# A change to a kernel

A Trainium2 kernel in raw Bass. Each change is traced through the code before it is run; then its result is given, and at the end why.

## The kernel

This version passes the check below. Parts that the changes do not touch are left out, as marked.

~~~python
from contextlib import ExitStack
# ... lines 2 to 7 stand in the diff
AX_X = mybir.AxisListType.X
P = 128
N, D = 3125, 256
T = -(-N // P)
NP = T * P
E = 50000
C = 392
NREL, NBASES = 8, 4
KS = 416
X, TOPK = 8, 2
H0 = 682
HH = H0 // 2
HC = 114
NHC = -(-H0 // HC)
CM = TOPK * T
KM = 56
EPS = 1e-5
# ... lines 25 to 36 stand in the diff
    rel_table = nc.dram_tensor("rel_table", [NP * NREL, D], F32)
    x_table = nc.dram_tensor("x_table", [NP, D], F32)
    h_table = nc.dram_tensor("h_table", [NP, D], F32)
    sorted_edges = [nc.dram_tensor(f"sorted_edges{l}", [P * KS, 1], I32) for l in range(2)]
    tok_in = nc.dram_tensor("tok_in", [KM * P, D], F32)
    tok_out = nc.dram_tensor("tok_out", [KM * P, D], F32)
    with ExitStack() as ctx:
        def sb(name, shape, dt=F32):
            return ctx.enter_context(nc.sbuf_tensor(name, shape, dt))
        def sem(name):
            return ctx.enter_context(nc.semaphore(name))
        x = sb("x", [P, T, D])
        hn = sb("hn", [P, T, D])
        consts = sb("consts", [P, 3 * P])
        ident, below, lane = (consts[:, i * P:(i + 1) * P] for i in range(3))
        ones = sb("ones", [P, P])
# ... lines 53 to 59 stand in the diff
        gidx = sb("gidx", [P, KS], I32)
        lists = sb("lists", [P, 2 * KS], I32)
        packed, gloc_i = lists[:, 0:KS], lists[:, KS:2 * KS]
        lg = lists[:, 0:4 * T * X].bitcast(F32).rearrange("p (i t e) -> p i t e", i=4, t=T)
        gloc = sb("gloc", [P, KS])
        sort_work = sb("sort_work", [P, 2 * X * CM])
        bucket = sort_work[:, 0:2 * C].rearrange("p (l c) -> p l c", l=2)
        msort = sort_work[:, :].rearrange("p (i e c) -> p i e c", i=2, e=X)
        place = sb("place", [P, 2, C], I32)
        load = sb("load", [P, 2, C], I32)
        block_of = sb("block_of", [1, 2, KS // BPW], I32)
        expert_of = sb("expert_of", [1, KM], I32)
# ... lines 72 to 78 left out
        cnt = sb("cnt", [P, 4, T])
        cnt_i = sb("cnt_i", [P, T], I32)
        hT = sb("hT", [P, 2, 2, P])
        gates = sb("gates", [P, TOPK, T])
        tops = sb("tops", [P, 2, T])
        choice = sb("choice", [P, TOPK, T])
        rank = sb("rank", [P, CM])
        tplace = sb("tplace", [P, 2, CM], I32)
        deg = sb("deg", [P, 2, T])
        ARENA = 4 * X * H0 + (NHC - 1) * X * D
        arena = sb("arena", [P, ARENA])
        def at(off, *shape, dt=F32, parts=P):
# ... lines 91 to 96 stand in the diff
                v = v.bitcast(dt)
            names = "abc"[:len(shape)]
# ... lines 99 to 113 stand in the diff
        hot = [at(o + 2 * GB * D, 2 * GB, P)]
        w2a = at(o, NHC - 1, X * D)
        acc0 = hn
        hnf = hn[:, :, :].rearrange("p a b -> p (a b)")
        xs = hnf[:, 0:XB * D].rearrange("p (j d) -> p j d", j=XB)
        o = XB * D
        xsT = hnf[:, o:o + 512].rearrange("p (j k d) -> p j k d", j=2, k=2)
        ys = hnf[:, o + 512:o + 1024].rearrange("p (j d) -> p j d", j=2)
# ... lines 122 to 138 left out
        hot.append(hnf[:, GB * 2 * D:GB * (2 * D + 2 * P)].rearrange("p (b n) -> p b n", n=P))
        o += 2 * GB * D
        w_root, w_neigh, bias1 = at(o, 2, D), at(o + 2 * D, 2, D), at(o + 4 * D, D, parts=1)
        e1w1, e1w2 = at(CM * D, 2, X * D), at(CM * D + 2 * X * D, 2, X * D)
        e1b = at(CM * D + 4 * X * D, 2, X * D, parts=1)
        acc = [acc0[:, :, :], accx, acch]
        width = [D, D + 1, 2 * D]
        ps = ctx.enter_context(nc.psum_tensor("ps", [P, 8, 512], F32))
# ... lines 147 to 157 stand in the diff
            sem, "var_out std_out normed turned turned_in routed".split())
        w_rel_out, rel_mm, rel_copied = map(sem, "w_rel_out rel_mm rel_copied".split())
        rel_stored = [sem("rel_stored0"), sem("rel_stored1")]
        gathered = [[sem(f"gathered{l}_{b}") for b in range(2 * GB)] for l in range(3)]
        hot_out = [sem(f"hot_out{l}") for l in range(3)]
        summed = [sem(f"summed{l}") for l in range(3)]
        added = [sem(f"added{l}") for l in range(3)]
        staged_g = [sem(f"staged_g{l}") for l in range(3)]
        squared, zeroed = sem("squared"), sem("zeroed")
        w13_in, w2_in, e1_in, wl_in = map(sem, "w13_in w2_in e1_in wl_in".split())
        lgm_out, exp_out, sent = map(sem, "lgm_out exp_out sent".split())
        xs_in = [sem(f"xs_in{j}") for j in range(XB)]
        xs_turned, xsT_in, h_mm, act_out, hid_out, hid_turned, hidT_act, hidT_dve, y_mm, y_out = map(
            sem, "xs_turned xsT_in h_mm act_out hid_out hid_turned hidT_act hidT_dve y_mm y_out".split())
        ys_stored = [sem("ys_stored0"), sem("ys_stored1")]
        back = [sem(f"back{g}") for g in range(CM // BG)]
        combined, combined_all, x_stored, root_mm, root_out, mean_out, neigh_mm, pre_out, h_out, h_stored = map(
            sem, "combined combined_all x_stored root_mm root_out mean_out neigh_mm pre_out h_out h_stored".split())
        gg_out, tanh_out, graph_done, out_stored = map(sem, "gg_out tanh_out graph_done out_stored".split())
        passed = {e: sem(f"passed_{e}") for e in ("sp", "pool", "act", "dve", "pe")}
        def hold(e, eng, semaphore, value):
            if isinstance(value, int):
                if value > 0:
                    eng.wait_ge(semaphore, value)
            else:
                eng.wait_ge(semaphore, value)
                eng.sem_inc(passed[e], 1)
# ... lines 185 to 190 left out
        def rounds(eng, n, body):
            body(0)
            with eng.Fori(1, n) as i:
                body(i)
        block = ctx.enter_context(nc.Block())
        @block.sync
        def _(sp):
            full = (T - 1) * P
            for i, name in enumerate(("src", "dst", "et")):
                sp.dma_start(raw[:, i, :], a[name]).then_inc(edges_in, 16)
# ... lines 201 to 206 stand in the diff
            sp.dma_start(x[0:N - full, T - 1, :], a["x"][full:N, :]).then_inc(x_in, 16)
            for r in range(NREL):
                sp.dma_start(wc[r::NREL, :], a["w_comp"][r:r + 1, :].to_broadcast([P // NREL, NBASES])
# ... lines 210 to 215 stand in the diff
                             ).then_inc(lists_init, 16)
            sp.wait_ge(zero_set, 2)
# ... lines 218 to 237 stand in the diff
                sp.dma_start(w13[:, i, :].rearrange("p (e h) -> p e h", e=X),
# ... lines 239 to 245 stand in the diff
            sp.wait_ge(added[0], KS)
            for k in range(NHC):
                n = min(HC, H0 - k * HC)
                if k == NHC - 1:
                    sp.wait_ge(sent, 16 * CM)
                sp.dma_start(w2[k][0:n, :].rearrange("p (e d) -> p e d", e=X),
                             a["w2"][:, k * HC:k * HC + n, :].rearrange("e h d -> h e d")).then_inc(w2_in, 16)
            def slots(l):
                sp.wait_ge(sent, 16 * CM * (l + 1))
                def load(k, j):
                    sp.dma_start(xs[:, j, :], tok_in[bass.ds(k * P, P), :]).then_inc(xs_in[j], 16)
                def store(k, j):
                    hold("sp", sp, y_out, k + (l * KM + 1))
                    sp.dma_start(tok_out[bass.ds(k * P, P), :], ys[:, j % 2, :]).then_inc(ys_stored[j % 2], 16)
# ... lines 260 to 274 left out
            for table, rows, ready, past, stored in ((x_table, hn, normed, 2 * T, x_stored),
                                                     (h_table, root, h_out, 0, h_stored)):
                for t in range(0, T, TG):
                    sp.wait_ge(ready, past + t + TG)
                    sp.dma_start(table[t * P:(t + TG) * P, :].rearrange("(t p) d -> p t d", p=P),
                                 rows[:, t:t + TG, :]).then_inc(stored, 16)
            sp.wait_ge(graph_done, 1)
            for k in range(2):
                for name, w in (("e1w1", e1w1), ("e1w2", e1w2)):
                    sp.dma_start(w[:, k, :].rearrange("p (e h) -> p e h", e=X),
# ... lines 285 to 287 left out
            sp.wait_ge(combined_all, 2)
            sp.dma_start(out[0:full, :].rearrange("(t p) d -> p t d", p=P), x[:, 0:T - 1, :]).then_inc(out_stored, 16)
            sp.dma_start(out[full:N, :], x[0:N - full, T - 1, :]).then_inc(out_stored, 16)
            sp.wait_ge(out_stored, 32)
# ... lines 292 to 300 stand in the diff
                pool.wait_ge(edges_placed, l + 1)
# ... lines 302 to 308 stand in the diff
                        hold("pool", pool, staged, (i * 2 + h + 1) * 2 + base)
                        for b in range(SB):
                            pool.indirect_dma_start(
# ... lines 312 to 319 stand in the diff
                        hold("pool", pool, staged_g[l], i * 2 + (h + 1))
                        for b in range(GB):
                            pool.indirect_dma_start(
                                gath[l][h * GB + b][:, 0:D], None, table[:, :],
                                bass.IndirectOffsetOnAxis(ap=stg_g[:, h, b:b + 1], axis=0),
                            ).then_inc(gathered[l][h * GB + b], 16)
                rounds(pool, KS // GB // 2, body)
            def send_tokens(l):
                pool.wait_ge(tokens_placed, l + 1)
                for c in range(CM):
                    pool.indirect_dma_start(
                        tok_in[:, :], bass.IndirectOffsetOnAxis(ap=tplace[:, 0, c:c + 1], axis=0),
                        hn[:, c % T, :], None, bounds_check=KM * P - 1, oob_is_err=False).then_inc(sent, 16)
            def bring_back(l):
                for j in range(2):
                    pool.wait_ge(ys_stored[j], 16 * (KM // 2) * (l + 1))
                for c in range(CM):
                    pool.indirect_dma_start(
                        y_back[:, c, :], None, tok_out[:, :],
                        bass.IndirectOffsetOnAxis(ap=tplace[:, 1, c:c + 1], axis=0)).then_inc(back[c // BG], 16)
            pool.wait_ge(lists_init, 32)
            scatter_edges(0)
            pool.wait_ge(list_ready, 1)
# ... lines 343 to 345 left out
            pool.wait_ge(tok_init, 16 * KM // 8)
# ... lines 347 to 349 left out
            pool.wait_ge(list_ready, 2)
# ... lines 351 to 357 left out
        def _(act):
# ... lines 359 to 361 left out
            def turn(n, used, per=1, base=0):
                def body(t, j):
                    hold("act", act, turned, t + (n * T + 1))
                    if not isinstance(t, int) or t >= 2:
                        hold("act", act, used, (t - 1) * per + base)
                    act.copy(hT[:, j, :, :].rearrange("p k d -> p (k d)"), ps[:, 6 + j, 0:D]).then_inc(turned_in, 1)
                return body
            def rel_part(t, j):
                turn(0, rel_mm, 4)(t, j)
                hold("act", act, rel_stored[j], (t - j) * 8)
                for g in range(4):
                    hold("act", act, rel_mm, t * 4 + g + 1)
                    act.copy(rel_out[:, j, g * 512:(g + 1) * 512], ps[:, g, :]).then_inc(rel_copied, 1)
# ... lines 375 to 377 left out
            def experts(l):
                g = l * KM
                def xsT_copy(k, j):
                    hold("act", act, xs_turned, k + (g + 1))
                    hold("act", act, h_mm, k + (g - 1))
                    act.copy(xsT[:, j, :, :].rearrange("p k d -> p (k d)"), ps[:, 5, 0:D]).then_inc(xsT_in, 1)
                def slot(k, j, last=False):
# ... lines 385 to 389 left out
                    else:
                        hold("act", act, hid_turned, k + g)
                        act.activation(hid[:, 0:D], ps[:, 0, 0:D], ACT.Gelu).then_inc(hid_out, 1)
# ... lines 393 to 410 left out
            def root_part(t, j):
                turn(2, root_mm)(t, j)
                hold("act", act, root_mm, t + 1)
                act.copy(root[:, bass.ds(t, 1), :], ps[:, j:j + 1, 0:D]).then_inc(root_out, 1)
            def neigh_part(t, j):
                turn(3, neigh_mm)(t, j)
                hold("act", act, pre_out, t + 1)
                act.activation(root[:, bass.ds(t, 1), :], root[:, bass.ds(t, 1), :], ACT.Relu).then_inc(h_out, 1)
            def stage(l, first=True, rest=True):
# ... lines 420 to 423 left out
                def body(i):
                    for h in range(2):
                        if not isinstance(i, int):
                            hold("act", act, summed[l], i * (2 * GB) + (h - 1) * GB)
                        act.copy(stg_g[:, h, 0:GB], gidx[:, bass.ds((i * 2 + h) * GB, GB)]).then_inc(staged_g[l], 1)
                        if l == 2 and h == 1:
                            squares(i, 0)
                        elif l == 2 and not isinstance(i, int):
                            squares(i - 1, 1)
                n = KS // GB // 2
                if first:
                    act.wait_ge(list_ready, 1 if l == 0 else 2)
# ... lines 436 to 455 left out
            act.activation(accx[:, :, 0:D], accx[:, :, 0:D], ACT.Tanh).then_inc(tanh_out, 1)
            std(4)
            pairs(act, turn(4, routed, base=T))
            softmax_exp(2)
# ... lines 460 to 471 stand in the diff
                    if t >= 2:
                        pe.wait_ge(turned_in, n * T + t - 1)
                    for k in range(2):
                        last = pe.transpose(ps[:, 6 + t % 2, k * P:(k + 1) * P], source(t, k), ident)
                    last.then_inc(turned, 1)
# ... lines 477 to 484 left out
            def rel_tile(t, j):
                for g in range(4):
                    if t:
                        pe.wait_ge(rel_copied, 4 * (t - 1) + g + 1)
                    for k in range(2):
                        last = pe.matmul(ps[:, g, :], hT[:, j, k, :],
# ... lines 491 to 496 stand in the diff
                        last = pe.matmul(ps[:, 4, t * X:(t + 1) * X], hT[:, j, k, :], rw[:, l, k, :],
                                         start=(k == 0), stop=(k == 1))
                    last.then_inc(routed, 1)
                return use
            def root_tile(t, j):
# ... lines 502 to 505 left out
                pe.matmul(ps[:, j, 0:D], ones[0:1, :], bias1, start=False, stop=True).then_inc(root_mm, 1)
            def neigh_tile(t, j):
                if t >= 2:
                    pe.wait_ge(pre_out, t - 1)
                for k in range(2):
                    last = pe.matmul(ps[:, 2 + j, 0:D], hT[:, j, k, :], w_neigh[:, k, :], start=(k == 0), stop=(k == 1))
                last.then_inc(neigh_mm, 1)
            def edge_sums(l):
                w = width[l]
                def body(i):
                    for h in range(2):
                        hold("pe", pe, hot_out[l], i * 2 + (h + 1))
                        for b in range(h * GB, (h + 1) * GB):
                            hold("pe", pe, gathered[l][b], (i + 1) * 16)
                            if l == 2:
                                hold("pe", pe, squared, i * (2 * GB) + (b + 1))
                            k = i * (2 * GB) + b
                            if not isinstance(i, int) or k >= 8:
                                hold("pe", pe, added[l], k - 7)
                            pe.matmul(ps[:, b % 8, 0:w], hot[l][:, b, :], gath[l][b][:, 0:w],
                                      start=True, stop=True).then_inc(summed[l], 1)
                rounds(pe, KS // GB // 2, body)
            def experts(l):
                g = l * KM
                def xs_turn(k, j):
                    hold("pe", pe, xs_in[j], (k - j + XB + g) * (16 // XB))
                    hold("pe", pe, xsT_in, k + g)
                    for c in range(2):
                        last = pe.transpose(ps[:, 5, c * P:(c + 1) * P], xs[:, j, c * P:(c + 1) * P], ident)
                    last.then_inc(xs_turned, 1)
                def hidden(k, j, e):
                    hold("pe", pe, xsT_in, k + (g + 1))
                    hold("pe", pe, hid_out, k + g)
                    if l == 0:
                        for w in range(2):
                            for b in range(2):
                                for c in range(2):
                                    last = pe.matmul(ps[:, 2 * w + b, 0:HH], xsT[:, j, c, :],
                                                     w13[:, 2 * w + c, bass.ds(e * H0 + b * HH, HH)],
                                                     start=(c == 0), stop=(c == 1))
                    else:
# ... lines 547 to 549 left out
                        last = pe.matmul(ps[:, 0, 0:D], ones[0:1, :], e1b[:, 0, bass.ds(e * D, D)],
                                         start=False, stop=True)
                    last.then_inc(h_mm, 1)
                def results(k, j, e):
# ... lines 554 to 557 left out
                    if l == 0:
                        for c in range(NHC):
                            n = min(HC, H0 - c * HC)
                            last = pe.matmul(ps[:, 4, 0:D], hidT[0:n, j, c, :], w2[c][0:n, bass.ds(e * D, D)],
                                             start=(c == 0), stop=(c == NHC - 1))
                    else:
# ... lines 564 to 566 left out
                        last = pe.matmul(ps[:, 4, 0:D], ones[0:1, :], e1b[:, 1, bass.ds(e * D, D)],
                                         start=False, stop=True)
                    last.then_inc(y_mm, 1)
                def hidden_turn(k):
                    hold("pe", pe, hid_out, k + (g + 1))
                    for c in range(NHC if l == 0 else 2):
                        n = min(HC, H0 - c * HC) if l == 0 else P
                        step = HC if l == 0 else P
                        last = pe.transpose(ps[0:n, 6 + c // 4, (c % 4) * P:(c % 4 + 1) * P],
                                            hid[:, c * step:c * step + n], ident)
                    last.then_inc(hid_turned, 1)
# ... lines 578 to 593 left out
                for j in range(XB):
                    slot(j, j)
                with pe.Fori(1, KM // XB - 1) as i:
                    for j in range(XB):
                        slot(i * XB + j, j)
# ... lines 599 to 609 stand in the diff
            turned_tiles(1, hn_half, router_tile(0))
            count(3, X)
            experts(0)
            pe.wait_ge(normed, 3 * T)
            pe.wait_ge(wl_in, 48)
# ... lines 615 to 622 left out
            count(4, X)
            experts(1)
        @block.vector
        def _(dve):
            steps = [0]
            def then(ins):
# ... lines 629 to 669 stand in the diff
                for l, to in ((0, dst), (1, src)):
                    then(dve.tensor_scalar(work_i[:, 0, :], to, 7, None, ALU.logical_shift_right))
# ... lines 672 to 703 stand in the diff
                    for u in range(U):
                        t = i * U + u
                        dve.bn_stats(stats[:, bass.ds(t, 1), :].rearrange("p a b -> p (a b)"),
                                     x[:, bass.ds(t, 1), :].rearrange("p a b -> p (a b)")).then_inc(stat_out, 1)
                dve.wait_ge(stat_out, n * T)
                then(dve.tensor_tensor(mean[:, :], stats[:, :, 1], stats[:, :, 4], ALU.add))
                then(dve.tensor_tensor(rstd[:, :], stats[:, :, 1], stats[:, :, 4], ALU.subtract))
                then(dve.tensor_tensor(rstd[:, :], rstd[:, :], rstd[:, :], ALU.mult))
                then(dve.tensor_scalar(rstd[:, :], rstd[:, :], 0.25, EPS, ALU.mult, ALU.add))
                then(dve.tensor_tensor(stats[:, :, 2], stats[:, :, 2], stats[:, :, 5], ALU.add))
                then(dve.scalar_tensor_tensor(rstd[:, :], stats[:, :, 2], 1.0 / D, rstd[:, :], ALU.mult, ALU.add))
                dve.tensor_scalar(mean[:, :], mean[:, :], 0.5, None, ALU.mult).then_inc(var_out, 1)
                dve.wait_ge(std_out, n)
                then(dve.reciprocal(rstd[:, :], rstd[:, :]))
                with dve.Fori(0, T // U) as i:
                    for u in range(U):
                        t = bass.ds(i * U + u, 1)
                        dve.tensor_scalar(hn[:, t, :], x[:, t, :], mean[:, t], rstd[:, t],
# ... lines 722 to 728 stand in the diff
            def edge_sums(l):
                w, lst = width[l], min(l, 1)
                def one_hot(i, h):
                    if not isinstance(i, int):
                        hold("dve", dve, summed[l], i * (2 * GB) + (h - 1) * GB)
                    nodes = gloc[:, bass.ds((i * 2 + h) * GB, GB)]
                    dve.tensor_tensor(hot[l][:, h * GB:(h + 1) * GB, :], over_n(lane, GB), over_p(nodes, P),
                                      ALU.is_equal).then_inc(hot_out[l], 1)
                def add(i, h):
                    for b in range(h * GB, (h + 1) * GB):
# ... lines 739 to 746 left out
                        dve.tensor_tensor(to, to, ps[:, b % 8:b % 8 + 1, 0:w], ALU.add).then_inc(added[l], 1)
                def body(i):
                    one_hot(i, 0)
                    if not isinstance(i, int):
                        add(i - 1, 1)
                    one_hot(i, 1)
                    add(i, 0)
# ... lines 754 to 756 left out
                dve.wait_ge(added[l], KS)
            def route(l):
# ... lines 759 to 762 left out
                dve.tensor_tensor(flat[1], flat[0], over_p(tops[:, 0, :], X), ALU.subtract).then_inc(lgm_out, 1)
# ... lines 764 to 775 left out
                then(dve.tensor_tensor(tops[:, 1, :], gates[:, 0, :], gates[:, 1, :], ALU.add))
                if l == 0:
                    then(dve.tensor_scalar(tops[:, 1, :], tops[:, 1, :], 1e-9, None, ALU.add))
                else:
                    then(dve.tensor_scalar(tops[:, 1, :], tops[:, 1, :], 1e-12, None, ALU.max))
                then(dve.reciprocal(tops[:, 1, :], tops[:, 1, :]))
                then(dve.tensor_tensor(gates[:, :, :], gates[:, :, :], over_n(tops[:, 1, :], TOPK), ALU.mult))
                then(dve.tensor_tensor(choice[:, :, :], choice[:, :, :], over_n(beyond, TOPK), ALU.add))
# ... lines 784 to 795 stand in the diff
                def slot(k, j, first=False):
                    if l == 0:
                        hold("dve", dve, act_out, k + 1)
                        dve.tensor_tensor(hid.rearrange("p (b h) -> p b h", b=2), hid.rearrange("p (b h) -> p b h", b=2),
                                          ps[:, 2:4, 0:HH], ALU.mult).then_inc(hid_out, 1)
                    if not first:
                        result(k - 1, 1 - j)
# ... lines 803 to 808 left out
                def result(k, j):
                    hold("dve", dve, y_mm, k + (g + 1))
                    hold("dve", dve, ys_stored[j], (k - j + g) * 8)
                    dve.tensor_copy(ys[:, j, :], ps[:, 4, 0:D]).then_inc(y_out, 1)
# ... lines 813 to 818 left out
            def combine(l):
                for c in range(CM):
                    if c % BG == 0:
                        dve.wait_ge(back[c // BG], 16 * BG * (l + 1))
                    if c >= T:
                        dve.wait_ge(combined, l * CM + c - T + 1)
                    t = c % T
                    dve.scalar_tensor_tensor(x[:, t, :], y_back[:, c, :], gates[:, c // T, t:t + 1], x[:, t, :],
# ... lines 827 to 841 stand in the diff
            edge_sums(0)
            dve.wait_ge(bias_in, 16)
            then(dve.tensor_tensor(acc0[:, :, :], acc0[:, :, :], over_n(bias0[:, :], T), ALU.add))
            then(dve.scalar_tensor_tensor(x[:, :, :], acc0[:, :, :], 0.0, x[:, :, :], ALU.max, ALU.add))
# ... lines 846 to 857 left out
            dve.tensor_tensor(accx[:, :, 0:D], accx[:, :, 0:D], over_p(deg[:, 1, :], D), ALU.mult).then_inc(mean_out, 1)
            dve.wait_ge(root_out, T)
            for t in range(T):
                dve.memset(acch[:, t, :], 0.0).then_inc(zeroed, 1)
                dve.wait_ge(neigh_mm, t + 1)
                dve.tensor_tensor(root[:, t, :], root[:, t, :], ps[:, 2 + t % 2, 0:D], ALU.add).then_inc(pre_out, 1)
# ... lines 864 to 872 left out
            dve.tensor_tensor(g, g, over_p(deg[:, 1, :], D), ALU.mult).then_inc(gg_out, 1)
            dve.wait_ge(tanh_out, 1)
            then(dve.tensor_tensor(x[:, :, :], x[:, :, :], g, ALU.add))
            dve.sem_inc(graph_done, 1)
# ... lines 877 to 882 left out
def kernel(**inputs):
# ... lines 884 to 888 left out
    def edges(name, fill):
        v = np.full(P * C, fill, np.int32)
        v[:E] = inputs[name]
        return v.reshape(P, C)
    i = np.arange(P)
    tiles = np.arange(T)
    small = np.concatenate([
        np.broadcast_to(tiles, (P, T)), np.broadcast_to(np.arange(X), (P, X)), np.broadcast_to(np.arange(X) + X, (P, X)),
        np.where(tiles[None, :] * P + i[:, None] >= N, 100, 0)], 1).astype(np.float32)
    rw = np.stack([c("L0_ffn_router_w"), c("L1_ffn_router_w")])
# ... lines 899 to 905 stand in the diff
        "w1": np.ascontiguousarray(c("L0_ffn_w1").transpose(0, 2, 1)),
        "w3": np.ascontiguousarray(c("L0_ffn_w3").transpose(0, 2, 1)),
        "w2": np.ascontiguousarray(c("L0_ffn_w2").transpose(0, 2, 1)),
        "W_root": c("L1_gnn_W_root"), "W_neigh": c("L1_gnn_W_neigh"),
        "e1w1": c("L1_ffn_w1"), "e1b1": c("L1_ffn_b1").reshape(1, X * D),
        "e1w2": c("L1_ffn_w2"), "e1b2": c("L1_ffn_b2").reshape(1, X * D),
# ... lines 912 to 919 left out
~~~

## The check

Each version is built for the chip and then run in the instruction-level simulator with its race detector on. The run must end, and the outputs must be finite and agree with the reference within bounds. A version can fail by a data race, a semaphore race, a deadlock, NaN or inf, wrong values, a read of memory that it has not written, or a refusal by the build. The simulator fills memory that was never written with NaN and refuses most reads of bytes that still belong to an earlier tile.

## Change 1, to the kernel above

~~~diff
--- before.py
+++ after.py
@@ -2,6 +2,7 @@
 import concourse.bass as bass
 from concourse import mybir
 F32 = mybir.dt.float32
+F16 = mybir.dt.float16
 I32 = mybir.dt.int32
 ALU = mybir.AluOpType
 ACT = mybir.ActivationFunctionType
@@ -25,12 +26,16 @@
 SKIP = 1.0e6
 PACK = 32768
 SB = 14
+C_SCAT = (224, C)
+PB = 4
+HALF_BITS = 11
+COUNT_1, COUNT_2 = 8, 16
 GB = 8
 BPW = 4
 TG = 5
 XB = 4
 BG = 10
-assert C * P >= E and C % (2 * SB) == 0 and KS % (2 * GB) == 0 and GB % BPW == 0
+assert C * P >= E and all(c % (2 * SB) == 0 and (C - c) % (2 * PB) == 0 for c in C_SCAT) and KS % (2 * GB) == 0 and GB % BPW == 0
 assert KS >= (E + T * (P - 1)) // P and KM >= (N * TOPK + X * (P - 1)) // P and T % 2 and KM % 2 == 0
 assert T ** BPW < 1 << 24 and P * PACK + N * NREL < 1 << 24 and NP * NREL <= PACK
 def program(nc, a, out):
@@ -53,7 +58,10 @@
         small = sb("small", [P, T + 2 * X + T])
         iota_t, iota_x, iota_x8 = small[:, 0:T], small[:, T:T + X], small[:, T + X:T + 2 * X]
         beyond = small[:, T + 2 * X:2 * T + 2 * X]
-        starts = sb("starts", [1, KS])
+        starts = sb("starts", [P, KM + BPW])
+        tok_starts, word_starts = starts[0:1, 0:KM], starts[:, KM:]
+        slot_word = sb("slot_word", [P, 2, BPW])
+        slot_word_i = sb("slot_word_i", [P, 2], I32)
         bias0 = sb("bias0", [P, D])
         rw = sb("rw", [P, 2, 2, X])
         wc = sb("wc", [P, NBASES])
@@ -91,6 +99,7 @@
             n = 1
             for d in shape:
                 n *= d
+            n = n // 2 if dt == F16 else n
             assert off + n <= ARENA
             v = arena[0:parts, off:off + n]
             if dt != F32:
@@ -99,15 +108,26 @@
             if len(shape) > 1:
                 v = v.rearrange(f"p ({' '.join(names)}) -> p {' '.join(names)}", **dict(zip(names[:-1], shape)))
             return v
-        hot_sort, scan_sort = at(0, T, C), at(T * C, T, C)
-        hot_flat, scan_flat = at(0, T * C), at(T * C, T * C)
-        basis_sb = at(0, NREL, NBASES, D)
+        hot_sort, scan_sort = at(0, T, C, dt=F16), at(T * C, T, C)
+        hot_flat, scan_flat = at(0, T * C, dt=F16), at(T * C, T * C)
+        basis_sb = [at(k * T * C, NREL, NBASES, D) for k in range(2)]
         w_rel = at(2 * T * C, 2, NREL, D)
         o = 2 * T * C + 2 * NREL * D
         rel_out = at(o, 2, NREL * D)
         raw = at(o, 3, C, dt=I32)
         work_i = at(o + 3 * C, 3, C, dt=I32)
         work_f = at(o + 6 * C, 2, C)
+        o += 2 * NREL * D
+        zeros = at(o, 8 * D)
+        perm_row = at(o, 2 * PB, 2, P, dt=F16)
+        perm_col = at(o + 2 * PB * P, 2 * PB, KS, dt=F16)
+        o += 2 * PB * P + PB * KS
+        count_h = at(o, KS + P, dt=F16)
+        count_cols, count_rows = count_h[:, 0:KS], count_h[:, KS:KS + P]
+        o += (KS + P) // 2
+        CP = C - C_SCAT[0]
+        row_of, col_of, part_a, part_b = (at(o + i * CP, CP) for i in range(4))
+        part_i = at(o + 4 * CP, CP, dt=I32)
         w13 = at(0, 4, X * H0)
         o = 4 * X * H0
         gath = [[at(o + b * D, D) for b in range(2 * GB)]]
@@ -147,11 +167,12 @@
         edges_in, consts_in, x_in, wc_in, bias_in, rw_in = map(
             sem, "edges_in consts_in x_in wc_in bias_in rw_in".split())
         basis_in = [sem("basis_in0"), sem("basis_in1")]
-        basis_used, set_pool, pad_set, zero_set, lists_init, tok_init = map(
-            sem, "basis_used set_pool pad_set zero_set lists_init tok_init".split())
+        set_pool, pad_set, zero_set, lists_init, tok_init = map(
+            sem, "set_pool pad_set zero_set lists_init tok_init".split())
         dve_step, ranked, counted, edges_placed, tokens_placed = map(
             sem, "dve_step ranked counted edges_placed tokens_placed".split())
         staged, list_in, list_ready = map(sem, "staged list_in list_ready".split())
+        word_out, words_in, perm_out, permuted = map(sem, "word_out words_in perm_out permuted".split())
         scattered = [sem("scattered0"), sem("scattered1")]
         stat_out = sem("stat_out")
         var_out, std_out, normed, turned, turned_in, routed = map(
@@ -201,6 +222,7 @@
             sp.dma_start(consts[:, :], a["c_mats"]).then_inc(consts_in, 16)
             sp.dma_start(small[:, :], a["c_small"]).then_inc(consts_in, 16)
             sp.dma_start(starts[:, :], a["c_starts"]).then_inc(consts_in, 16)
+            sp.dma_start(count_h, a["c_count"]).then_inc(consts_in, 16)
             sp.wait_ge(zero_set, 1)
             sp.dma_start(x[:, 0:T - 1, :], a["x"][0:full, :].rearrange("(t p) d -> p t d", p=P)
                          ).then_inc(x_in, 16)
@@ -210,6 +232,11 @@
                              ).then_inc(wc_in, 16)
             sp.dma_start(bias0[:, :], a["bias0"].to_broadcast([P, D])).then_inc(bias_in, 16)
             sp.dma_start(rw[:, :, :, :], a["rw"]).then_inc(rw_in, 16)
+            bases = a["basis"].rearrange("(s q b) o -> q s (b o)", q=P // 4, b=NBASES)
+            for k in range(2):
+                for r in range(NREL):
+                    sp.dma_start(basis_sb[k][r::NREL, :, :, :].rearrange("p a b c -> p a (b c)"),
+                                 bases[k * P // NREL:(k + 1) * P // NREL]).then_inc(basis_in[k], 16)
             sp.wait_ge(pad_set, 2)
             for l, pad in ((0, packed), (1, gloc_i)):
                 sp.dma_start(sorted_edges[l][:, :].rearrange("(p k) o -> p (k o)", p=P), pad
@@ -218,20 +245,16 @@
             rows = 8
             tok_p = tok_in[:, :].rearrange("(p r) d -> p (r d)", p=P)
             for q in range(KM // rows):
-                sp.dma_start(tok_p[:, q * rows * D:(q + 1) * rows * D], hnf[:, 0:rows * D]).then_inc(tok_init, 16)
-            bases = a["basis"].rearrange("(s q b) o -> q s (b o)", q=P // 4, b=NBASES)
-            sp.wait_ge(edges_placed, 1)
-            for k in range(2):
-                if k:
-                    sp.wait_ge(basis_used, 1)
-                for r in range(NREL):
-                    sp.dma_start(basis_sb[r::NREL, :, :, :].rearrange("p a b c -> p a (b c)"),
-                                 bases[k * P // NREL:(k + 1) * P // NREL]).then_inc(basis_in[k], 16)
+                sp.dma_start(tok_p[:, q * rows * D:(q + 1) * rows * D], zeros[:, 0:rows * D]).then_inc(tok_init, 16)
             def store_rel(t, j):
                 hold("sp", sp, rel_copied, t * 4 + 4)
                 sp.dma_start(rel_table[bass.ds(t * (P * NREL), P * NREL), :].rearrange("(p r) d -> p (r d)", r=NREL),
                              rel_out[:, j, :]).then_inc(rel_stored[j], 16)
             pairs(sp, store_rel)
+            for l in range(2):
+                sp.wait_ge(word_out, l + 1)
+                sp.dma_start(block_of[0:1, l, :], slot_word_i[0:KS // BPW, l:l + 1]).then_inc(words_in, 16)
+            sp.wait_ge(permuted, CP)
             sp.wait_ge(edges_placed, 2)
             sp.wait_ge(rel_mm, 4 * T)
             for i, name in enumerate(("w1", "w1", "w3", "w3")):
@@ -239,7 +262,7 @@
                              a[name][:, (i % 2) * P:(i % 2 + 1) * P, :].rearrange("e c h -> c e h")).then_inc(w13_in, 16)
             def load_list(l):
                 for h in range(2):
-                    sp.wait_ge(scattered[h], 16 * (C // 2) * (l + 1))
+                    sp.wait_ge(scattered[h], 16 * sum(C_SCAT[0:l + 1]) // 2)
                 sp.dma_start(packed, sorted_edges[l][:, :].rearrange("(p k) o -> p (k o)", p=P)
                              ).then_inc(list_in, 16)
             load_list(0)
@@ -292,9 +315,9 @@
         @block.gpsimd
         def _(pool):
             pool.memset(x[:, T - 1, :], 0.0).then_inc(zero_set, 1)
-            pool.memset(hnf[:, 0:8 * D], 0.0).then_inc(zero_set, 1)
+            pool.memset(zeros, 0.0).then_inc(zero_set, 1)
             pool.memset(ones[:, :], 1.0).then_inc(set_pool, 1)
-            pool.memset(packed, P * PACK + N * NREL).then_inc(pad_set, 1)
+            pool.memset(packed, 0).then_inc(pad_set, 1)
             pool.memset(gloc_i, P * PACK + N).then_inc(pad_set, 1)
             halves = [0]
             def scatter_edges(l):
@@ -302,7 +325,7 @@
                 base = halves[0]
                 def body(i):
                     for h in range(2):
-                        hold("pool", pool, scattered[h], (i + l * (C // SB // 2)) * (16 * SB))
+                        hold("pool", pool, scattered[h], (i + base // 4) * (16 * SB))
                         at_ = bass.ds((i * 2 + h) * SB, SB)
                         pool.tensor_copy(stg_place[:, h, :], place[:, l, at_]).then_inc(staged, 1)
                         pool.tensor_copy(stg_load[:, h, :], load[:, l, at_]).then_inc(staged, 1)
@@ -312,8 +335,8 @@
                                 sorted_edges[l][:, :], bass.IndirectOffsetOnAxis(ap=stg_place[:, h, b:b + 1], axis=0),
                                 stg_load[:, h, b:b + 1], None, bounds_check=P * KS - 1, oob_is_err=False,
                             ).then_inc(scattered[h], 16)
-                rounds(pool, C // SB // 2, body)
-                halves[0] += C // SB * 2
+                rounds(pool, C_SCAT[l] // SB // 2, body)
+                halves[0] += C_SCAT[l] // SB * 2
             def gather(l, table):
                 def body(i):
                     for h in range(2):
@@ -460,12 +483,12 @@
             experts(1)
         @block.tensor
         def _(pe):
-            pe.wait_ge(consts_in, 48)
+            pe.wait_ge(consts_in, 64)
             pe.wait_ge(set_pool, 1)
             def count(n, buckets):
                 pe.wait_ge(ranked, n)
-                pe.matmul(ps[:, 7, 0:buckets], below, cnt[:, 0, 0:buckets], start=True, stop=True)
-                pe.matmul(ps[:, 7, 64:64 + buckets], ones[:, :], cnt[:, 0, 0:buckets], start=True, stop=True
+                pe.matmul(ps[:, 4, 416:416 + buckets], below, cnt[:, 0, 0:buckets], start=True, stop=True)
+                pe.matmul(ps[:, 4, 464:464 + buckets], ones[:, :], cnt[:, 0, 0:buckets], start=True, stop=True
                           ).then_inc(counted, 1)
             def turned_tiles(n, source, use):
                 def turn(t):
@@ -491,6 +514,21 @@
                                          w_rel[:, k, 2 * g:2 * g + 2, :].rearrange("p a b -> p (a b)"),
                                          start=(k == 0), stop=(k == 1))
                     last.then_inc(rel_mm, 1)
+                if t in (COUNT_1, COUNT_2):
+                    count(1 if t == COUNT_1 else 2, T)
+            def permute():
+                n = CP // PB // 2
+                def body(i):
+                    for h in range(2):
+                        hold("pe", pe, perm_out, i * 2 + (h + 1))
+                        for b in range(h * PB, (h + 1) * PB):
+                            for part in range(2):
+                                last = pe.matmul(ps[:, 4 + part, 0:KS], perm_row[:, b, part, :], perm_col[:, b, :],
+                                                 start=(isinstance(i, int) and i == 0 and b == 0),
+                                                 stop=(isinstance(i, int) and i == n - 1 and b == 2 * PB - 1))
+                            last.then_inc(permuted, 1)
+                rounds(pe, n - 1, body)
+                body(n - 1)
             def router_tile(l):
                 def use(t, j):
                     for k in range(2):
@@ -599,11 +637,11 @@
                 for j in range(XB):
                     slot(KM - XB + j, j, last=(j == XB - 1))
                 results(KM - 1, 1, expert(KM - 1))
-            count(1, T)
             pe.wait_ge(w_rel_out, 1)
             pe.wait_ge(normed, T)
             turned_tiles(0, hn_half, rel_tile)
-            count(2, T)
+            permute()
+            pe.wait_ge(list_ready, 1)
             edge_sums(0)
             pe.wait_ge(rw_in, 16)
             pe.wait_ge(normed, 2 * T)
@@ -629,41 +667,52 @@
                 steps[0] += 1
                 ins.then_inc(dve_step, 1)
                 dve.wait_ge(dve_step, steps[0])
+            def also(ins):
+                steps[0] += 1
+                ins.then_inc(dve_step, 1)
             def over_p(row, n):
                 return row.unsqueeze(2).to_broadcast([row.shape[0], row.shape[1], n])
             def over_n(row, n):
                 return row.unsqueeze(1).to_broadcast([row.shape[0], n, row.shape[1]])
-            def rank_items(buckets, b, c, hots, scans, hots_flat, scans_flat, iota, result):
-                then(dve.tensor_tensor(hots, over_n(buckets, b), over_p(iota, c), ALU.is_equal))
+            def rank_items(buckets, b, c, hots, scans, hots_flat, scans_flat, result):
+                for j in range(b):
+                    also(dve.tensor_scalar(hots[:, j, :], buckets, float(j), None, ALU.is_equal))
+                dve.wait_ge(dve_step, steps[0])
                 then(dve.tensor_tensor_scan(scans_flat, hots_flat, hots_flat, 0.0, ALU.add, ALU.max))
                 then(dve.tensor_copy(upto[:, 1:b + 1], scans[:, :, c - 1]))
                 dve.tensor_tensor(cnt[:, 0, 0:b], upto[:, 1:b + 1], upto[:, 0:b], ALU.subtract).then_inc(ranked, 1)
                 count_no[0] += 1
                 dve.wait_ge(counted, count_no[0])
-                then(dve.tensor_scalar(cnt_i[:, 0:b], ps[:, 7, 64:64 + b], float(P - 1), None, ALU.add))
+                then(dve.tensor_scalar(cnt_i[:, 0:b], ps[:, 4, 464:464 + b], float(P - 1), None, ALU.add))
                 then(dve.tensor_scalar(cnt_i[:, 0:b], cnt_i[:, 0:b], 65535 - (P - 1), None, ALU.bitwise_and))
                 then(dve.tensor_copy(cnt[:, 1, 0:b], cnt_i[:, 0:b]))
                 then(dve.tensor_tensor_scan(cnt[:, 2, 0:b], cnt[:, 1, 0:b], cnt[:, 1, 0:b], 0.0, ALU.add, ALU.max))
                 then(dve.tensor_tensor(cnt[:, 3, 0:b], cnt[:, 2, 0:b], cnt[:, 1, 0:b], ALU.subtract))
-                then(dve.tensor_tensor(cnt[:, 3, 0:b], cnt[:, 3, 0:b], ps[:, 7, 0:b], ALU.add))
+                then(dve.tensor_tensor(cnt[:, 3, 0:b], cnt[:, 3, 0:b], ps[:, 4, 416:416 + b], ALU.add))
                 then(dve.scalar_tensor_tensor(cnt[:, 3, 0:b], cnt[:, 3, 0:b], -1.0, upto[:, 0:b], ALU.add, ALU.subtract))
-                then(dve.tensor_tensor(scans, scans, over_p(cnt[:, 3, 0:b], c), ALU.add))
-                then(dve.tensor_tensor(scans, scans, hots, ALU.mult))
+                for j in range(b):
+                    also(dve.scalar_tensor_tensor(scans[:, j, :], scans[:, j, :], cnt[:, 3, j:j + 1], hots[:, j, :],
+                                                  ALU.add, ALU.mult))
+                dve.wait_ge(dve_step, steps[0])
                 then(dve.tensor_reduce(result, scans.rearrange("p b c -> p c b"), AX_X, ALU.add))
             count_no = [0]
-            def slot_buckets(b, n, compare, result):
+            def slot_experts(b, n, compare, result):
                 ends = cnt[0:1, 2, 0:b]
                 cmp = compare.rearrange("p (k b) -> p k b", b=b)
-                then(dve.tensor_tensor(cmp, over_n(ends, n), over_p(starts[:, 0:n], b), ALU.is_le))
+                then(dve.tensor_tensor(cmp, over_n(ends, n), over_p(tok_starts, b), ALU.is_le))
                 then(dve.tensor_reduce(scan_row[:, 0:n], cmp, AX_X, ALU.add))
                 then(dve.tensor_scalar(result, scan_row[:, 0:n], float(b - 1), None, ALU.min))
-            def pack_blocks(l):
-                of = slot_block.rearrange("p (w j) -> p w j", j=BPW)
+            scan_row = gloc[0:1, :]
+            def slot_blocks(l):
+                cmp = scan_sort[:, 0:BPW, 0:T]
+                then(dve.tensor_tensor(cmp, over_n(cnt[:, 2, 0:T], BPW), over_p(word_starts, T), ALU.is_le))
+                of = slot_word[:, l, :]
+                then(dve.tensor_reduce(of, cmp, AX_X, ALU.add))
+                then(dve.tensor_scalar(of, of, float(T - 1), None, ALU.min))
                 for j in range(BPW - 2, -1, -1):
-                    then(dve.scalar_tensor_tensor(of[:, :, j], of[:, :, j + 1], float(T), of[:, :, j], ALU.mult, ALU.add))
-                then(dve.tensor_copy(block_of[:, l, :], of[:, :, 0]))
-            scan_row = gloc[0:1, :]
-            slot_block = at(KS * T, KS, parts=1)
+                    then(dve.scalar_tensor_tensor(of[:, j:j + 1], of[:, j + 1:j + 2], float(T), of[:, j:j + 1],
+                                                  ALU.mult, ALU.add))
+                dve.tensor_copy(slot_word_i[:, l:l + 1], of[:, 0:1]).then_inc(word_out, 1)
             def read_edges():
                 dve.wait_ge(edges_in, 48)
                 src, dst, et = (raw[:, i, :] for i in range(3))
@@ -672,32 +721,55 @@
                     dve.tensor_copy(bucket[:, l, :], work_i[:, 0, :])
                     then(dve.tensor_scalar(work_i[:, 1 + l, :], to, P - 1, None, ALU.bitwise_and))
                 then(dve.scalar_tensor_tensor(work_f[:, 0, :], src, float(NREL), et, ALU.mult, ALU.add))
+                then(dve.tensor_scalar(work_f[:, 0, :], work_f[:, 0, :], -1.0, float(N * NREL), ALU.mult, ALU.add))
+                then(dve.tensor_scalar(work_f[:, 0, :], work_f[:, 0, :], 0.0, None, ALU.max))
                 then(dve.scalar_tensor_tensor(load[:, 0, :], work_i[:, 1, :], float(PACK), work_f[:, 0, :],
                                               ALU.mult, ALU.add))
                 then(dve.scalar_tensor_tensor(load[:, 1, :], work_i[:, 2, :], float(PACK), dst, ALU.mult, ALU.add))
             def sort_edges(l):
-                rank_items(bucket[:, l, :], T, C, hot_sort, scan_sort, hot_flat, scan_flat, iota_t, sort_f[:, 0, :])
+                rank_items(bucket[:, l, :], T, C, hot_sort, scan_sort, hot_flat, scan_flat, sort_f[:, 0, :])
                 then(dve.tensor_copy(sort_i[:, 0, :], sort_f[:, 0, :]))
                 then(dve.tensor_scalar(sort_i[:, 1, :], sort_i[:, 0, :], P - 1, None, ALU.bitwise_and))
                 then(dve.tensor_scalar(sort_i[:, 0, :], sort_i[:, 0, :], 7, None, ALU.logical_shift_right))
+                then(dve.tensor_scalar(sort_f[:, 1, :], bucket[:, l, :], float(T), SKIP, ALU.is_ge, ALU.mult))
+                if l == 0:
+                    rest = slice(C_SCAT[0], C)
+                    then(dve.tensor_copy(row_of, sort_i[:, 1, rest]))
+                    then(dve.tensor_tensor(col_of, sort_i[:, 0, rest], sort_f[:, 1, rest], ALU.add))
+                    then(dve.tensor_scalar(part_i, load[:, 0, rest], HALF_BITS, None, ALU.logical_shift_right))
+                    then(dve.tensor_copy(part_a, part_i))
+                    then(dve.tensor_scalar(part_i, load[:, 0, rest], (1 << HALF_BITS) - 1, None, ALU.bitwise_and))
+                    then(dve.tensor_copy(part_b, part_i))
                 then(dve.scalar_tensor_tensor(sort_f[:, 0, :], sort_i[:, 1, :], float(KS), sort_i[:, 0, :],
                                               ALU.mult, ALU.add))
-                then(dve.tensor_scalar(sort_f[:, 1, :], bucket[:, l, :], float(T), SKIP, ALU.is_ge, ALU.mult))
                 then(dve.tensor_tensor(place[:, l, :], sort_f[:, 0, :], sort_f[:, 1, :], ALU.add))
-                slot_buckets(T, KS, at(0, KS * T, parts=1), slot_block)
-                pack_blocks(l)
                 dve.sem_inc(edges_placed, 1)
+                slot_blocks(l)
+            def permute():
+                dve.wait_ge(tok_init, 16 * KM // 8)
+                def body(i):
+                    for h in range(2):
+                        if not isinstance(i, int):
+                            hold("dve", dve, permuted, i * (2 * PB) + (h - 1) * PB)
+                        for b in range(h * PB, (h + 1) * PB):
+                            c = bass.ds(i * (2 * PB) + b, 1)
+                            dve.tensor_scalar(perm_col[:, b, :], count_cols, col_of[:, c], None, ALU.is_equal)
+                            for part, of in enumerate((part_a, part_b)):
+                                last = dve.tensor_scalar(perm_row[:, b, part, :], count_rows, row_of[:, c], of[:, c],
+                                                         ALU.is_equal, ALU.mult)
+                        last.then_inc(perm_out, 1)
+                rounds(dve, CP // PB // 2, body)
             sort_f = at(0, 2, C)
             sort_i = at(2 * C, 2, C, dt=I32)
             def relation_weights():
                 dve.wait_ge(wc_in, 16 * NREL)
                 for k in range(2):
                     dve.wait_ge(basis_in[k], 16 * NREL)
-                    then(dve.tensor_scalar(w_rel[:, k, :, :], basis_sb[:, :, 0, :], wc[:, 0:1], None, ALU.mult))
+                    then(dve.tensor_scalar(w_rel[:, k, :, :], basis_sb[k][:, :, 0, :], wc[:, 0:1], None, ALU.mult))
                     for b in range(1, NBASES):
-                        then(dve.scalar_tensor_tensor(w_rel[:, k, :, :], basis_sb[:, :, b, :], wc[:, b:b + 1],
+                        then(dve.scalar_tensor_tensor(w_rel[:, k, :, :], basis_sb[k][:, :, b, :], wc[:, b:b + 1],
                                                       w_rel[:, k, :, :], ALU.mult, ALU.add))
-                    dve.sem_inc(basis_used if k == 0 else w_rel_out, 1)
+                dve.sem_inc(w_rel_out, 1)
             def layer_norm(n):
                 U = 5
                 with dve.Fori(0, T // U) as i:
@@ -722,7 +794,15 @@
                                           ALU.subtract, ALU.mult).then_inc(normed, 1)
             def unpack(l):
                 dve.wait_ge(list_in, 16 * (l + 1))
-                dve.tensor_scalar(gidx[:, :], packed, PACK - 1, None, ALU.bitwise_and)
+                if l == 0:
+                    dve.wait_ge(permuted, CP)
+                    then(dve.tensor_copy(gloc[:, :], packed))
+                    then(dve.tensor_tensor(gloc[:, :], gloc[:, :], ps[:, 5, 0:KS], ALU.add))
+                    then(dve.scalar_tensor_tensor(packed, ps[:, 4, 0:KS], float(1 << HALF_BITS), gloc[:, :],
+                                                  ALU.mult, ALU.add))
+                then(dve.tensor_scalar(gidx[:, :], packed, PACK - 1, None, ALU.bitwise_and))
+                if l == 0:
+                    then(dve.tensor_scalar(gidx[:, :], gidx[:, :], -1.0, float(N * NREL), ALU.mult, ALU.add))
                 then(dve.tensor_scalar(gloc_i, packed, 15, None, ALU.logical_shift_right))
                 then(dve.tensor_copy(gloc[:, :], gloc_i))
                 dve.sem_inc(list_ready, 1)
@@ -784,12 +864,12 @@
                 ch = choice[:, :, :].rearrange("p a b -> p (a b)")
                 m0, m1 = (msort[:, i, :, :] for i in range(2))
                 rank_items(ch, X, CM, m0, m1, m0.rearrange("p a b -> p (a b)"), m1.rearrange("p a b -> p (a b)"),
-                           iota_x, rank[:, :])
+                           rank[:, :])
                 then(dve.tensor_scalar(tplace[:, 1, :], rank[:, :], 0.0, None, ALU.max))
                 then(dve.tensor_scalar(ch, ch, float(X), SKIP, ALU.is_ge, ALU.mult))
                 then(dve.tensor_tensor(tplace[:, 0, :], rank[:, :], ch, ALU.add))
                 cm2 = msort[0:1, :, :, :].rearrange("p j a b -> p (j a b)")[:, 0:KM * X]
-                slot_buckets(X, KM, cm2, expert_of[:, :])
+                slot_experts(X, KM, cm2, expert_of[:, :])
                 dve.sem_inc(tokens_placed, 1)
             def experts(l):
                 g = l * KM
@@ -827,15 +907,16 @@
                                              ALU.mult, ALU.add).then_inc(combined, 1)
                 dve.wait_ge(combined, (l + 1) * CM)
                 dve.sem_inc(combined_all, 1)
-            dve.wait_ge(consts_in, 48)
+            dve.wait_ge(consts_in, 64)
             then(dve.memset(upto[:, :], 0.0))
             read_edges()
-            sort_edges(0)
             dve.wait_ge(x_in, 32)
-            dve.wait_ge(tok_init, 16 * KM // 8)
             layer_norm(1)
             relation_weights()
+            sort_edges(0)
             sort_edges(1)
+            permute()
+            dve.wait_ge(words_in, 32)
             dve.wait_ge(turned_in, T)
             then(dve.memset(acc0[:, :, :], 0.0))
             unpack(0)
@@ -899,7 +980,10 @@
     arrays = {
         "x": c("x"), "src": edges("src", NP), "dst": edges("dst", NP), "et": edges("edge_type_8", 0),
         "c_mats": np.concatenate([np.eye(P), i[:, None] < i[None, :], np.broadcast_to(i, (P, P))], 1).astype(np.float32),
-        "c_small": small, "c_starts": (np.arange(KS, dtype=np.float32) * P)[None],
+        "c_small": small,
+        "c_starts": np.concatenate([np.broadcast_to(np.arange(KM), (P, KM)),
+                                    i[:, None] * BPW + np.arange(BPW)], 1).astype(np.float32) * P,
+        "c_count": np.broadcast_to(np.concatenate([np.arange(KS), i]), (P, KS + P)).astype(np.float16),
         "basis": c("L0_gnn_basis").reshape(NBASES * D, D), "w_comp": c("L0_gnn_w_comp"),
         "bias0": c("L0_gnn_bias").reshape(1, D), "bias1": c("L1_gnn_b").reshape(1, D),
         "rw": np.ascontiguousarray(rw.reshape(2, X, 2, P).transpose(3, 0, 2, 1)),
~~~

### Trace

1. The hunks in order.
   - Constants: F16, `C_SCAT = (224, 392)`, `PB = 4`, `HALF_BITS = 11`, `COUNT_1/2`.
   - `starts` becomes [P, 60]; `slot_word` and `slot_word_i` are new.
   - Arena views: `hot_sort` in F16, two `basis_sb`, `zeros`, `perm_row`, `perm_col`, `count_h`, `row_of` to `part_i`.
   - Semaphores: `basis_used` goes; `word_out`, `words_in`, `perm_out`, `permuted` come.
   - SP: `count_h` load, early basis loads, `zeros` as token fill, `block_of` by DMA, a new wait before `w13`, new scatter count.
   - Pool: `zeros` memset, pad value 0, `C_SCAT` trips.
   - PE: counts move to bank 4; `permute` uses banks 4 and 5.
   - DVE: ranking by bucket, `slot_blocks`, inverted key, `permute`, `unpack`, new order.
   - Host: `c_starts`, `c_count`.

2. Arena offsets in words: T*C = 9800 and ARENA = 21824 + 10240 = 32064. `hot_sort` is 0..4900, `scan_sort` 9800..19600, the bases 0..8192 and 9800..17992, `w_rel` 19600..23696, `rel_out` 23696..27792, `zeros` 27792..29840. `perm_row` is 27792..28816, `perm_col` 28816..30480, `count_h` ..30752, the four lists ..31424, `part_i` ..31592. It fits. The SBUF tensors themselves shrink: 1664 bytes of `starts` become 240, with a few tens of bytes added.

3. Do the overlaps race? `basis_sb` is loaded before the sorts and read in `relation_weights`, each op through `then`, before `sort_edges(0)` writes `hot_sort`. `raw`, `work_i` and `work_f` share `rel_out`, but they are read only in `read_edges`, ahead of `w_rel_out`. `perm_row` shares `zeros`: DVE `permute` begins with `dve.wait_ge(tok_init, 16 * KM // 8)`, which is 112 = 7 DMAs of 16, the full total. The overlaps inside the sort close on `then`.

4. `w13` covers 0..21824, including `scan_sort`, and `edges_placed` now rises before `slot_blocks` uses `scan_sort[:, 0:BPW, 0:T]`. Does the load overwrite that compare? SP first passes `sp.wait_ge(word_out, 2)`, which follows the second `slot_blocks` reduction. `w_rel` is covered by `rel_mm >= 4 * T`. No race.

5. `hot[0]` lies at 25920..27968, over the start of `perm_row`. DVE writes it in `edge_sums(0)`, after `unpack(0)` waited `permuted >= CP`, so PE has finished reading. It also lies over `rel_out[:, 1]`, as before; the `packed` load still follows the `rel_out` stores on SP. The change leaves that relation alone.

6. Scatter counts: l = 0 makes 224/28 = 8 trips, each raising `staged` by 4, so 32; `halves` adds 224//14*2 = 32. For l = 1, `base // 4` = 8 is the number of earlier trips, and the hold is (i + 8) * 224. `load_list(0)` waits 16*224//2 = 1792 = 8*14*16 per half; l = 1 waits 16*616//2 = 4928 = 22*224. Both are exact totals.

7. DVE/PE `permute`: CP = 168, 21 trips. PE runs `body(0)`, Fori 1..19, `body(20)`. `perm_out` reaches 42 and PE waits up to 20*2+2 = 42. `permuted` reaches 21*8 = 168. DVE at i = 1, h = 0 waits 8 - 4 = 4: first half consumed. A middle trip i = 10, h = 1 waits 80, which is all of trips 0 to 9. The last, i = 20, h = 1, waits 160. In each case the half being rewritten has been read. `perm_out` sits on the last DVE write of a half; the queue is strict FIFO and PE waits for that completion.

8. Accumulation: `start` only at i = 0, b = 0, once per bank; `stop` at the end. The Trainium skill's PSUM page says a `first_mm` clears the written-bits of the whole bank. Could a count in bank 4 break the open group? `count(2)` is issued inside `rel_tile` at t = 16, before `permute`, and `count(3)` comes after `edge_sums`. Columns 416..440 and 464..488 lie inside 512. No second group is open.

9. Bank conflicts: DVE reads bank 4 after `counted`; PE's second count waits `ranked` 2 and its permute waits `perm_out`, both raised after those reads. DVE then reads banks 4 and 5 in `unpack`, and PE's `edge_sums(0)` writes eight banks behind the added `pe.wait_ge(list_ready, 1)`. For `count(3)`, `experts(0)` cannot reach bank 4 until tokens are sent, after ranking. Clean.

10. Deadlock? PE at t = 8 and 16 waits `ranked`; DVE reaches both sorts without waiting on anything but `counted`. SP stalls in `store_rel` meanwhile, then sends the words. DVE waits `words_in >= 32` only after `permute`, and PE reaches `permute` without SP's words. No cycle.

11. Values: key = lane*32768 + 25000 - (src*8+et), at most 127*32768 + 25000 = 4186536; shifted by 11 that is 2044, the low half at most 2047. Both are exact in fp16's 11-bit significand. Padding edges have src 3200: 25000 - 25600 is clamped to 0, and `col_of` carries SKIP, so no column matches. Each real slot receives one edge, either scattered or permuted, with 0 from the other, so `gloc + ps5 + 2048*ps4` restores the key.

12. An empty slot now decodes to lane 0 and row 25000. Does it add a wrong value to node 0? Row 25000 is node 3125, relation 0; `x[:, T - 1, :]` is zeroed there, its norm is (0 - 0)*rstd = 0, and its table row is 0. It is inside the 25600 rows. Width 256 for l = 0 carries no degree column. Closed.

13. `slot_blocks`: `word_starts` is (4p+j)*128, and the `ones` matmul gives `cnt[:, 2]` on all partitions. The fold gives the sum of block_j * 25**j, below 2**24. SP moves 104 words from `slot_word_i[0:104, l:l+1]` to `block_of[0:1, l, :]`: equal element counts, but shapes [104, 1] and [1, 104]. Whether the builder insists on equal shapes is not shown. The DVE wait on 32 guards its reads.

14. `also` batches independent bucket rows, then waits once for their full `dve_step`; each row in `scans` is touched alone. The scan writes F32 from F16 zeros and ones, so no low-precision sum arises. `unpack` takes one PSUM input per instruction, as the PSUM page requires.

15. `consts_in` rises to 64 and both visible waits follow. ACT's lines 359 to 361 and the declaration of DRAM dtypes are left out, so an old wait of 48 or a dtype mapping cannot be checked.

16. No printed line gives a fault. The riskiest new access is the reuse of banks 4 and 5 and `perm_row` after the permutation; it is closed by `dve.wait_ge(permuted, CP)` and `pe.wait_ge(list_ready, 1)`. The remaining doubt is a build refusal over the `block_of` DMA shape or the F16 bitcast. The forecast is a pass.

Verdict before the run: it passes the check (chance of passing: 77 in 100).

### Result

The version passed the check.

## Why change 1 passed

A near version deadlocked:

~~~text
DeadlockException: Deadlock detected!
simulate(): machine quiescent with 19 timeline(s) still parked — deadlock:
  core 0 I-100: parked on SemWait { wait: SyncWait { sync_type: semaphore, id: 121, ant_name: Some("word_out"), wait_mode: sem_ge_imm, wait_value: Some(1), wait_reg: None }, receive_overhead_ns: 0 }
  core 0 I-1878: parked on SemWait { wait: SyncWait { sync_type: semaphore, id: 137, ant_name: Some("rel_stored0"), wait_mode: sem_ge_imm, wait_value: Some(16), wait_reg: None }, receive_overhead_ns: 4 }
[cut]
~~~

From that version to this one:

~~~diff
--- before.py
+++ after.py
@@ -251,8 +251,8 @@
                 sp.dma_start(rel_table[bass.ds(t * (P * NREL), P * NREL), :].rearrange("(p r) d -> p (r d)", r=NREL),
                              rel_out[:, j, :]).then_inc(rel_stored[j], 16)
+            pairs(sp, store_rel)
             for l in range(2):
                 sp.wait_ge(word_out, l + 1)
                 sp.dma_start(block_of[0:1, l, :], slot_word_i[0:KS // BPW, l:l + 1]).then_inc(words_in, 16)
-            pairs(sp, store_rel)
             sp.wait_ge(permuted, CP)
             sp.wait_ge(edges_placed, 2)
~~~

The easiest place to break is SP's order. `word_out` 1 comes from `slot_blocks` inside `sort_edges(0)`, behind `dve.wait_ge(counted, ...)`. The first count is issued by PE only in `rel_tile` at t = `COUNT_1` = 8. Reaching tile 8 needs ACT to copy tiles, and ACT's `rel_part`, before it copies into `rel_out`, holds `rel_stored[j]` at `(t - j) * 8`: for t = 2, j = 0 that is 16, one store by SP.

In the near version SP sits at `sp.wait_ge(word_out, l + 1)` before any `store_rel`. The message names both parked waits, I-100 on `word_out` >= 1 and I-1878 on `rel_stored0` >= 16. The rest of the ring is cut from the message and follows from the code: likely `rel_copied` stops at 8, PE at t = 3 needs 9, the count at t = 8 is never issued, and DVE stays on `counted`.

Here `pairs(sp, store_rel)` stands first. SP stores every tile as it is copied, tiles 8 and 16 are reached, both counts run, and the words are sent afterwards; DVE needs them only at `dve.wait_ge(words_in, 32)`. The rule comes from the code: a queue's wait must not precede its own work that the awaited signal needs.

On a chip. No chip run of this version is shown, and a pass in the simulator leaves that open.

The trace in hindsight. The forecast was right. Step 10 decided it: "SP stalls in store_rel meanwhile, then sends the words" gives the protecting order. It never names ACT's hold on `rel_stored[j]`, the link that makes the order necessary.

Step 10 is false in "without waiting on anything but `counted`": DVE also waits `x_in` 32, `std_out`, `wc_in` and `basis_in` before the sorts. Step 12's "node 0" is false: an empty slot adds to lane 0 of its own block.

The pass settles step 13's doubt on the [104, 1] to [1, 104] DMA and step 16's on the F16 bitcast, for build and simulator only. Step 15 rested on left-out lines.

To carry over. When a count is moved inside a tile loop and its result returns by a DMA queue that also drains that loop, trace the ring through every engine and check that the queue's drain is issued before its wait for the result.
